# A change to a kernel

A Trainium2 kernel in raw Bass. Each change is traced through the code before it is run; then its result is given, and at the end why.

## The inputs

From the reference program:

~~~python
kernel_name = 'mk_adaln_d1_jaxref_r4_dd7f69'
_drawn_inputs = setup_inputs
def setup_inputs(seed: int=0):
    np.random.seed(seed)
    _w = jnp.asarray
    def _L0_attn_setup():
        import jax, jax.numpy as jnp
        import numpy as np
        BH = 32
        BW = 32
        key = jax.random.key(seed)
        k1, k2, k3, k4 = jax.random.split(key, 4)
        B, S, K, N = (2, 512, 1024, 1024)
        data = jax.random.normal(k1, (B, S, K), dtype=jnp.float32)
        weight = jax.random.normal(k2, (N, K), dtype=jnp.float32) * 0.02
        bias = jax.random.normal(k3, (N,), dtype=jnp.float32) * 0.02
        Nb, Kb = (N // BH, K // BW)
        block_on = jax.random.uniform(k4, (Nb, Kb)) < 0.3
        mask = jnp.repeat(jnp.repeat(block_on, BH, axis=0), BW, axis=1).astype(jnp.int32)
        return {'data': data, 'mask': mask, 'weight': weight, 'bias': bias}
    _L0_attn_in = _L0_attn_setup()
    def _L0_ffn_setup():
        import jax, jax.numpy as jnp
        import numpy as np
        D_MODEL = 1024
        D_FF = 2752
        def _dequant_matmul(x, w_int, s):
            w = w_int.astype(jnp.float32) * s
            return x @ w.T
        key = jax.random.key(seed)
        ks = jax.random.split(key, 7)
        x = jax.random.normal(ks[0], (4, 512, D_MODEL), dtype=jnp.float32)
        gate_w = jax.random.randint(ks[1], (D_FF, D_MODEL), -128, 128, dtype=jnp.int32)
        up_w = jax.random.randint(ks[2], (D_FF, D_MODEL), -128, 128, dtype=jnp.int32)
        down_w = jax.random.randint(ks[3], (D_MODEL, D_FF), -128, 128, dtype=jnp.int32)
        gate_s = jax.random.uniform(ks[4], (D_FF, 1), dtype=jnp.float32) * 0.01
        up_s = jax.random.uniform(ks[5], (D_FF, 1), dtype=jnp.float32) * 0.01
        down_s = jax.random.uniform(ks[6], (D_MODEL, 1), dtype=jnp.float32) * 0.01
        return {'x': x, 'gate_w': gate_w, 'gate_s': gate_s, 'up_w': up_w, 'up_s': up_s, 'down_w': down_w, 'down_s': down_s}
    _L0_ffn_in = _L0_ffn_setup()
    _L0_c = _w((lambda *s: np.random.randn(*s).astype(np.float32) * 0.05)(1, 1024))
    _L0_wmod = _w((lambda *s: np.random.randn(*s).astype(np.float32) * 0.05)(1024, 6 * 1024) * 1024 ** (-0.5))
    _d = {'L0_attn_data': _L0_attn_in['data'], 'L0_attn_mask': _L0_attn_in['mask'], 'L0_attn_weight': _L0_attn_in['weight'], 'L0_attn_bias': _L0_attn_in['bias'], 'L0_ffn_gate_w': _L0_ffn_in['gate_w'], 'L0_ffn_gate_s': _L0_ffn_in['gate_s'], 'L0_ffn_up_w': _L0_ffn_in['up_w'], 'L0_ffn_up_s': _L0_ffn_in['up_s'], 'L0_ffn_down_w': _L0_ffn_in['down_w'], 'L0_ffn_down_s': _L0_ffn_in['down_s'], 'L0_c': _L0_c, 'L0_wmod': _L0_wmod}
    _x0 = _d['L0_attn_data']
    _d['L0_attn_data'] = jax.random.normal(jax.random.fold_in(jax.random.key(seed), 1), (1, 2048, 1024), dtype=_x0.dtype)
    del _x0
    return _d
def setup_inputs(seed=0):
    import zlib
    import numpy as np
    out = dict(_drawn_inputs(seed))
    spreads = {}
    factors = {'L0_attn_bias': 7.937}
    for name, (base, spread) in spreads.items():
        noise = np.random.default_rng([zlib.crc32(name.encode()), seed]).standard_normal(out[name].shape)
        drawn = base * np.exp(spread * noise) if base else spread * noise
        out[name] = jnp.asarray(drawn.astype(out[name].dtype))
    for name, factor in factors.items():
        out[name] = (out[name] * factor).astype(out[name].dtype)
    return out
~~~

## The kernel

This version passes the check below. Parts that the changes do not touch are left out, as marked.

~~~python
from contextlib import ExitStack
import concourse.bass as bass
from concourse import mybir
F32 = mybir.dt.float32
F16 = mybir.dt.float16
I32 = mybir.dt.int32
ALU = mybir.AluOpType
ACT = mybir.ActivationFunctionType
AXX = mybir.AxisListType.X
P = 128
EPS = 1e-5
GATE_FLOOR = 0.25
def adaln_kernel(nc, data, mask, weight, bias, gate_w, gate_s, up_w, up_s, down_w, down_s, c_in, wmod, out):
    T, D = data.shape[1], data.shape[2]
# ... lines 15 to 19 left out
    NT = T // P
    H = 512
    FT = F // P
# ... lines 23 to 25 left out
    assert FL == P // 2 and NF % 2 == 0 and D == 2 * H and KA == KT * Q
    BT = H // P
    NB = T // H
# ... lines 29 to 33 left out
    LO = 2048.0
# ... lines 35 to 37 left out
    x1_d = nc.dram_tensor("x1_scratch", (NT, P, D), F32).ap()
    h_d = nc.dram_tensor("h_scratch", (NT, P, 2 * D), F16).ap()
    h_blk = h_d.rearrange("(b t) p e -> b p t e", t=BT)
# ... lines 41 to 47 left out
    with ExitStack() as ctx:
        ctx.enter_context(nc.allow_non_contiguous_dma(reason="the scales of the weights, once, 22 KB"))
        def sem(name):
            return ctx.enter_context(nc.semaphore(name))
        wgu = ctx.enter_context(nc.sbuf_tensor("wgu", [P, FT * 2 * D + D], F16))
        wgu_u = wgu[:, :].rearrange("p (u e) -> p u e", e=D)
        gbs = ctx.enter_context(nc.sbuf_tensor("gbs", [P, D], F32))
# ... lines 55 to 76 left out
        NS = 3
        stg = [carve(0, 4 * D, I32) for _ in range(NS)]
        trn = [carve(0, 4 * D, I32) for _ in range(NS)]
        h2 = carve(1, 2 * 2 * H * NF, F16).rearrange("p (s c t) -> p s c t", s=2, c=NF)
        wd = carve(1, 2 * NF * D, F16).rearrange("p (c d) -> p c d", c=NF)
        hT_in = carve(1, 2 * 2 * D * BT, F16).rearrange("p (t e) -> p t e", t=BT)
        hT = hT_in.rearrange("p t (s c k) -> p s c t k", s=2, c=KT)
        stage1 = top[1]
        io = [carve(1, 4 * H) for _ in range(4)]
        tmp = carve(1, 4 * H)
# ... lines 87 to 92 left out
        silu = carve(1, 4 * H)
# ... lines 94 to 97 left out
        PIECE = KT * H
        mp = [pre[:, 8192 + PIECE * k:8192 + PIECE * (k + 1)] for k in range(NM)]
        mp.append(pre[:, 8192 - PIECE:8192])
        mp += [work[:, (NF * s + 4) * H // 2:(NF * s + 4) * H // 2 + PIECE] for s in range(2)]
# ... lines 102 to 106 left out
        acc = [acc_a, hf, acc_a, hf, acc_a, gbs[:, :]]
# ... lines 108 to 132 left out
        pA = ctx.enter_context(nc.psum_tensor("pA", [P, 4, H], F32))
        pB = ctx.enter_context(nc.psum_tensor("pB", [P, 4, H], F32))
        z1T, z2T = pB[:, 0:2, :], pB[:, 2:4, :]
        colp = pB[:, 2, 0:2 * KT]
        colp2 = pA[:, 1, 0:2 * KT]
        sump = [bank[:, 0:QB * KT] for bank in (pA[:, 2], pA[:, 3], pA[:, 1], pB[:, 3])]
        rowp = [pB[:, 2:4, :].rearrange("p h n -> p (h n)"),
                pB[:, 0:2, :].rearrange("p h n -> p (h n)")]
# ... lines 141 to 149 left out
        piece_scaled = sem("piece_scaled")
# ... lines 151 to 162 left out
        gb_ready = sem("gb_ready")
# ... lines 164 to 175 left out
        xg_ready = sem("xg_ready")
# ... lines 177 to 184 left out
        unit_loaded = [sem(f"unit_loaded{k}") for k in range(NS)]
        unit_turned = sem("unit_turned")
# ... lines 187 to 190 left out
        ht_loaded = sem("ht_loaded")
# ... lines 192 to 195 left out
        down_done = sem("down_done")
        down_read = sem("down_read")
        tmp_ready = sem("tmp_ready")
        scaled = sem("scaled")
        res_ready = sem("res_ready")
        x1_loaded = [sem(f"x1_loaded{k}") for k in range(4)]
# ... lines 202 to 209 stand in the diff
        assert GU % 2 == 0 and (ND - 1) % GU == 0
        def dn_unit(j, i):
            return GU // FC * j + i // FC, i % FC
        primed = (h2_done, res_ready, dn_turned, dn_cast, down_read)
        PRIMED = 1
        NCONST = 12
        block = ctx.enter_context(nc.Block())
        class Tile:
            def __init__(self, j, o):
                self.j, self.o = j, o
                self.n, self.half, self.par = 2 * j + o, j + o // 2, o % 2
            def __add__(self, d):
                return Tile(self.j, self.o + d)
        LAST = NT - 1
        FIRST_LOOPED, PAIRS = 5, (NT - 8) // 2
        def static(t, lo, hi):
            return not isinstance(t.n, int) or lo <= t.n <= hi
        def each_tile(eng, step, first=0):
            for i in range(first, FIRST_LOOPED):
                step(Tile(0, i))
            with eng.Fori(0, PAIRS) as j:
                step(Tile(j, FIRST_LOOPED))
                step(Tile(j, FIRST_LOOPED + 1))
            for i in range(FIRST_LOOPED + 2 * PAIRS, NT + 1):
                step(Tile(0, i))
        def units(t):
            if static(t, 2, LAST):
# ... lines 237 to 244 stand in the diff
            return {0: [], 1: [], 2: [], 3: [Tile(0, 0)], 4: [Tile(0, 1), Tile(0, 2)]}.get(t.n if isinstance(t.n, int) else None, [t + (-2)])
        def mask_quarter(eng, q):
            w = wst[q % 2].rearrange("p (b i) -> p b i", i=Q)
            bits = msum[q].rearrange("p (b o) -> p b o", o=1).to_broadcast([P, QB * KT, Q])
            eng.tensor_tensor(w, w, bits, ALU.mult).then_inc(w_masked[q % 2], 1)
        def halves_of(v, h, src):
            if v in (2, 5):
                return [(acc[v][:, h * H:(h + 1) * H], src)]
# ... lines 253 to 255 left out
        def wait_summed(eng, m):
            if m in DVE_SUMMED:
                eng.wait_ge(dve_summed, DVE_SUMMED[m])
            else:
                eng.wait_ge(pool_summed, POOL_SUMMED[m])
        @block.sync
        def _(sp):
            def load_x(t):
                sp.dma_start(xt[t.par], x_v[t.n]).then_inc(x_loaded[t.par], 16)
            def load_piece(m):
                if NM <= m < 3 * NM:
                    wait_summed(sp, m - NM)
                elif m == 3 * NM:
# ... lines 269 to 276 stand in the diff
                    for a in range(A):
                        rows = slice(Q * a, Q * (a + 1))
                        if isinstance(c, int) and c == FT:
                            for gg in range(2):
                                sp.dma_start(dst[rows, 2 * gg:2 * gg + 2], gu_l[gg][a]).then_inc(unit_loaded[s], 16)
                        else:
                            sp.dma_start(dst[rows], gu_v[g][c, a]).then_inc(unit_loaded[s], 16)
# ... lines 284 to 297 left out
            load_x(Tile(0, 0))
            load_piece(0)
            load_piece(1)
            load_x(Tile(0, 1))
# ... lines 302 to 310 left out
            for i in range(2):
                sp.wait_ge(x_copied, i + 1)
                sp.wait_ge(z_done[0], i + 1)
                load_x(Tile(0, i + 2))
            for m in range(6, 10):
                load_piece(m)
            def step(t):
                if static(t, 1, LAST - 3):
                    sp.wait_ge(z_done[0], t.n + 2)
                    sp.wait_ge(xg_ready, t.n + 2)
# ... lines 321 to 334 stand in the diff
            load_piece(11)
            sp.wait_ge(t_done[0], NT)
            sp.dma_start(ds, down_s.rearrange("n o -> o n").to_broadcast([P, D])).then_inc(ds_loaded, 16)
            sp.wait_ge(unit_cast, NU)
            def load_dn(j, i):
                dq, fq = dn_unit(j, i)
                if not isinstance(j, int) or j or i >= 2:
                    sp.wait_ge(dn_turned, GU * j + i - 1 + PRIMED)
# ... lines 343 to 345 left out
            with sp.Fori(0, ND // GU) as j:
                for i in range(GU):
                    load_dn(j, i)
            sp.wait_ge(dn_turned, ND - 1 + PRIMED)
# ... lines 350 to 352 left out
            sp.wait_ge(dn_cast, ND + PRIMED)
            G = 2 * BT
            def load_x1(b, g):
                if not isinstance(b, int) or b or g >= 4:
                    sp.wait_ge(res_stored[g % 4], 32 * b + 16 * (g // 4))
                sp.dma_start(io[g % 4], x1_d[BT * b + g // 2, :, (g % 2) * H:(g % 2 + 1) * H])\
                  .then_inc(x1_loaded[g % 4], 16)
            def store_block(b, last):
                for k in range(2):
                    sp.wait_ge(x1_stored[k], 16 * NT // 2)
                for g in range(4):
                    load_x1(b, g)
                if not last:
# ... lines 366 to 372 stand in the diff
                      .then_inc(res_stored[g % 4], 16)
                    if g < 4:
                        load_x1(b, g + 4)
            store_block(0, False)
            with sp.Fori(1, NB - 1) as b:
                store_block(b, False)
            store_block(NB - 1, True)
            for k in range(4):
                sp.wait_ge(res_stored[k], 16 * (2 * NT // 4))
        @block.gpsimd
        def _(pool):
# ... lines 384 to 397 left out
            for k, s in enumerate(primed):
                pool.memset(spare[:, k:k + 1], 0.0).then_inc(s, PRIMED)
# ... lines 400 to 405 left out
            def rstd_of(L, n):
                pool.wait_ge(mv_done[L], n + 1)
                pool.tensor_tensor(ve[L], mv[L][:, 1:2], eps, ALU.add).then_inc(ve_done[L], 1)
                pool.wait_ge(ve_done[L], n + 1)
                pool.tensor_tensor(rstd[L], ve[L], mhalf, ALU.pow).then_inc(rstd_done[L], 1)
            def add_bias(t):
                pool.wait_ge(x_loaded[t.par], 16 * t.half + 16)
                pool.tensor_tensor(xg[t.par], xt[t.par], gab, ALU.add).then_inc(xg_ready, 1)
            rstd_of(0, 0)
            pool.tensor_copy(xg[0], xt[0]).then_inc(x_copied, 1)
# ... lines 416 to 422 stand in the diff
                n = KT // 2
                while n > 1:
                    link(pool.tensor_tensor(w[:, 0:n], w[:, 0:n], w[:, n:2 * n], ALU.add))
                    n //= 2
# ... lines 427 to 432 stand in the diff
                mask_quarter(pool, q)
            def lo_part(r):
                pool.wait_ge(hi_ready, r.n + 1)
                pool.tensor_tensor(hs[r.par][:, 1, :], hf, hs[r.par][:, 0, :], ALU.subtract).then_inc(lo_ready, 1)
                pool.wait_ge(lo_ready, r.n + 1)
# ... lines 438 to 448 stand in the diff
                    pool.wait_ge(ga_ready, 1)
                    pool.wait_ge(x_copied, 2)
                    for i in range(2):
                        pool.tensor_tensor(xg[i], xg[i], gab, ALU.add).then_inc(xg_ready, 1)
                for r in trailing(t):
                    lo_part(r)
                if static(t, 0, LAST):
                    rstd_of(1, t.n)
                    pool.wait_ge(x1_ready, t.n + 1)
                if static(t, 0, LAST - 2):
                    add_bias(t + 2)
                if static(t, 0, LAST):
# ... lines 461 to 476 stand in the diff
            act.wait_ge(c_loaded, 16)
            act.activation(csil, cvec, ACT.Silu).then_inc(silu_c_done, 1)
            def scale_right(v):
                m = 2 * v + 1
                act.wait_ge(piece_loaded[SLOT[m]], PIECE_COUNT[m])
                w = mp[SLOT[m]].rearrange("p (t n) -> p t n", t=KT)
                for t in range(KT):
                    last = act.activation(w[:, t], w[:, t], ACT.Copy, scale=csil[:, t:t + 1])
# ... lines 485 to 490 stand in the diff
            act.wait_ge(cols1_ready, 2)
            def shift_scale(dst, src, L):
                for c in range(KT):
                    last = act.activation(dst[:, c, :], src[:, c, :], ACT.Identity,
                                          scale=colm[:, (2 * L + 1) * KT + c:(2 * L + 1) * KT + c + 1],
                                          bias=colm[:, 2 * L * KT + c:2 * L * KT + c + 1])
# ... lines 497 to 500 left out
            def turn_out(t):
                act.wait_ge(t_done[0], t.n + 1)
                if static(t, 2, NT):
                    act.wait_ge(attn_done, t.n - 1)
                shift_scale(hT1[t.par], z1T_c, 0).then_inc(hT1_ready, 1)
            turn_out(Tile(0, 0))
            act.dma_start(gab, bias.rearrange("(o n) -> o n", o=1).to_broadcast([P, D])).then_inc(bias_loaded, 16)
            for s_in, s_col, r in ((gate_s, sgs, 0), (up_s, sus, P // 2)):
                for a in range(A):
# ... lines 510 to 517 stand in the diff
                act.wait_ge(t_done[1], r.n + 1)
                if static(r, 1, NT):
                    act.wait_ge(lo_ready, r.n)
                shift_scale(hf_c, z2T_c, 1).then_inc(hf_ready, 1)
                act.wait_ge(hf_ready, r.n + 1)
                if static(r, 2, NT):
                    act.wait_ge(h_stored[r.par], 16 * r.half)
                act.activation(hs[r.par][:, 0, :], hf, ACT.Copy).then_inc(hi_ready, 1)
            def step(t):
                tile = t.n if isinstance(t.n, int) else None
                if static(t, 0, LAST - 1):
                    turn_out(t + 1)
                if tile in (1, 2):
                    scale_right(tile + 2)
                if tile == 2:
# ... lines 533 to 541 stand in the diff
                    second_input(Tile(0, 2))
                    wait_summed(act, 9)
                    cast_units(t)
                else:
# ... lines 546 to 551 stand in the diff
                act.wait_ge(h2_done, n + PRIMED)
                act.activation(silu, pA[:, 2 * k, :], ACT.Silu, scale=sgs[:, bass.ds(c, 1)]).then_inc(silu_done, 1)
                act.wait_ge(h2_done, n + 1 + PRIMED)
                act.activation(h2[:, 0, c, :], pA[:, 2 * k + 1, :], ACT.Copy, scale=1.0 / LO).then_inc(h2hi_done, 1)
            def last_tile_out(n):
                k, lo_h, up_h = 2 * ((NF - 1) % 2), slice(0, FL), slice(FL, P)
                act.wait_ge(gu_done, n + 1)
                act.wait_ge(h2_done, n + PRIMED)
                act.activation(silu[up_h], pA[lo_h, k, :], ACT.Silu, scale=sgs[lo_h, FT:NF]).then_inc(silu_done, 1)
                act.wait_ge(h2_done, n + 1 + PRIMED)
                act.activation(h2[lo_h, 0, FT, :], pA[up_h, k, :], ACT.Copy, scale=1.0 / LO)
                act.activation(h2[up_h, 0, FT, :], pA[up_h, k, :], ACT.Copy, scale=1.0 / LO).then_inc(h2hi_done, 1)
            def dn_out(j, i):
                dq, fq = dn_unit(j, i)
                act.wait_ge(dn_turned, GU * j + i + 1 + PRIMED)
                dst = wd[:, CF * fq:CF * (fq + 1), bass.ds(P * dq, P)]
                act.activation(dst, dtrn.rearrange("p (c d) -> p c d", c=CF), ACT.Copy).then_inc(dn_cast, 1)
            def last_dn_out():
                act.wait_ge(dn_turned, ND + PRIMED)
                act.activation(wd[0:FL, FT, :], dlast_trn[0:FL, :], ACT.Copy)
                act.activation(wd[FL:P, FT, :], dlast_trn[FL:P, :], ACT.Copy, scale=1.0 / LO).then_inc(dn_cast, 1)
            def out_half(q, k):
                act.wait_ge(down_done, q + 1)
                act.wait_ge(res_ready, q + PRIMED)
                act.activation(tmp, pB[:, 2 * k, :], ACT.Copy).then_inc(tmp_ready, 1)
            def down_out(b):
                with act.Fori(0, BT) as ts:
                    for k in range(2):
                        out_half(2 * BT * b + 2 * ts + k, k)
            tile_out(0, 0, 0)
            second_input(Tile(0, LAST))
            tile_out(1, 1, 1)
            for k in range(2):
                act.wait_ge(x1_stored[k], 16 * NT // 2)
                act.wait_ge(h_stored[k], 16 * NT // 2)
            act.wait_ge(gb_ready, 1)
            with act.Fori(0, ND // GU) as j:
                i = 0
                for k, count in enumerate(UNITS_AFTER):
                    tile_out(4 * j + 2 + k, 4 * j + 2 + k, k % 2)
                    for _ in range(count):
                        dn_out(j, i)
# ... lines 594 to 601 stand in the diff
                with act.Fori(0, FT // 2) as j:
                    for k in range(2):
                        tile_out(NF * b + 2 * j + k, 2 * j + k, k)
                tile_out(NF * b + FT - 1, FT - 1, 0)
                last_tile_out(NF * b + FT)
                down_out(b)
        @block.tensor
        def _(pe):
            def transpose(L, t):
# ... lines 611 to 613 left out
                if static(t, 1, NT):
# ... lines 615 to 618 left out
            def attend(t, h, ks=range(KT)):
                if h == 0:
                    pe.wait_ge(hT1_ready, t.n + 1)
                    if static(t, 2, NT):
                        pe.wait_ge(pair_free, t.n - 1)
                for c in ks:
                    last = pe.matmul(pA[:, 2 * t.par + h, :], hT1[t.par][:, c, :], wT[:, c, h * H:(h + 1) * H],
# ... lines 626 to 634 left out
            def gate_row(v, dst):
                for h in range(2):
                    wait_summed(pe, 2 * v + h)
                for h in range(2):
                    last = pe.matmul(dst[:, h * H:(h + 1) * H], two.to_broadcast([P, P]), acc[v][:, h * H:(h + 1) * H],
# ... lines 640 to 645 left out
            transpose(0, Tile(0, 0))
# ... lines 647 to 652 left out
            attend(Tile(0, 0), 0, range(KT // 2))
            mask_total_of(2)
            mask_total_of(3)
            transpose(0, Tile(0, 1))
            attend(Tile(0, 0), 0, range(KT // 2, KT))
            attend(Tile(0, 1), 0)
            for k in range(2):
                pe.wait_ge(w_turned[k], 2)
            attend(Tile(0, 0), 1)
            gate_row(2, rowp[0])
            transpose(0, Tile(0, 2))
            attend(Tile(0, 1), 1)
            def step(t):
                tile = t.n if isinstance(t.n, int) else None
                if static(t, 0, LAST):
                    attend(t, 0)
                if static(t, 0, LAST - 1):
                    transpose(0, t + 1)
                if tile == 4:
                    transpose(1, Tile(0, 1))
# ... lines 673 to 676 left out
                if static(t, 0, LAST):
                    attend(t, 1)
                if tile == 3:
                    pe.wait_ge(pair_free, 3)
                    for v in (3, 4):
                        columns(v, colp2[:, KT * (v - 3):KT * (v - 2)])
                if tile == 4:
# ... lines 684 to 690 stand in the diff
                        for s in range(2):
                            last = pe.matmul(pA[:, 2 * k + g, :], wgu_u[:, 2 * c + g, P * kc:P * (kc + 1)], hT[:, s, kc],
                                             start=(kc == 0 and s == 0), stop=(kc == KT - 1 and s == 1))
                last.then_inc(gu_done, 1)
            def last_gate_up(n):
                pe.wait_ge(pair_free, NT + n - 1)
# ... lines 697 to 701 left out
            def down(b, ts, k):
                q = 2 * BT * b + 2 * ts + k
                pe.wait_ge(pair_free, NT + NF * b + FT)
                for c in range(FT):
                    for s in range(2):
                        pe.matmul(pB[:, 2 * k + s, :], h2[:, s, c, bass.ds(P * ts, P)], wd[:, c, k * H:(k + 1) * H],
                                  start=(c == 0), stop=(c == FT - 1 and s == 1))
                pe.wait_ge(pair_free, NT + NF * b + NF)
                pe.matmul(pB[:, 2 * k, :], h2[:, 0, FT, bass.ds(P * ts, P)], wd[:, FT, k * H:(k + 1) * H],
                          start=False, stop=True).then_inc(down_done, 1)
                pe.wait_ge(down_read, q + PRIMED)
            def ffn_block(b, first):
                pe.wait_ge(unit_cast, NU)
                if first:
# ... lines 716 to 723 stand in the diff
                last_gate_up(NF * b + FT)
                pe.wait_ge(hf_ready, NT)
                pe.wait_ge(gb_ready, 1)
                pe.wait_ge(dn_cast, ND + PRIMED)
                with pe.Fori(0, BT) as ts:
                    for k in range(2):
                        down(b, ts, k)
            ffn_block(0, True)
            with pe.Fori(1, NB) as b:
                ffn_block(b, False)
        @block.vector
        def _(dve):
# ... lines 736 to 741 left out
            def stats(L, n, src):
                for h in range(2):
                    dve.bn_stats(bnst[L][:, 6 * h:6 * h + 6], src[:, h * H:(h + 1) * H])
                dve.drain()
                dve.bn_aggr(mv[L], bnst[L]).then_inc(mv_done[L], 1)
            def normalise(L, t):
                z, src = ((z1, xt[t.par]), (z2, x1[t.par]))[L]
                dve.wait_ge(rstd_done[L], t.n + 1)
                if static(t, 1, NT):
                    dve.wait_ge(t_done[L], t.n)
                dve.tensor_scalar(z.rearrange("p (c a i) -> p a c i", c=KT, a=A),
                                  src.rearrange("p (a c i) -> p a c i", c=KT, a=A),
                                  mv[L][:, 0:1], rstd[L], ALU.subtract, ALU.mult).then_inc(z_done[L], 1)
# ... lines 755 to 758 left out
            def residual(t):
                dve.wait_ge(attn_done, t.n + 1)
                if static(t, 2, NT):
                    dve.wait_ge(x1_stored[t.par], 16 * t.half)
                ps = pA[:, 2 * t.par:2 * t.par + 2, :].rearrange("p h n -> p (h n)")
                dve.tensor_tensor(x1[t.par], ps, ga, ALU.mult).then_inc(pair_free, 1)
                dve.wait_ge(pair_free, t.n + 1)
                dve.wait_ge(xg_ready, t.n + 1)
# ... lines 767 to 774 stand in the diff
                        dve.wait_ge(unit_cast, u - NS + 1)
                    dve.transpose(trn[s].rearrange("p (c b i) -> p c b i", c=KT, b=A),
                                  stg[s].rearrange("p (b c i) -> p c b i", b=A, c=KT)).then_inc(unit_turned, 1)
            def clamp_gate(dst, tmp_row, src):
                link(dve.tensor_scalar(tmp_row, src, 0.0, -0.5, ALU.is_ge, ALU.add))
                link(dve.tensor_scalar(dst.bitcast(I32), src.bitcast(I32), 0x7FFFFFFF, None, ALU.bitwise_and))
                link(dve.scalar_tensor_tensor(out=dst, in0=dst, scalar=2 * GATE_FLOOR, in1=tmp_row,
                                              op0=ALU.max, op1=ALU.mult))
            def sum_half(v, h):
                m = 2 * v + h
                dve.wait_ge(piece_loaded[SLOT[m]], PIECE_COUNT[m])
                if v in (2, 3, 4):
                    dve.wait_ge(acc_used, v - 1)
                w = mp[SLOT[m]].rearrange("p (t n) -> p t n", t=KT)
                link(*[dve.tensor_scalar(dst, src, csil[:, 0:1], None, ALU.mult) for dst, src in halves_of(v, h, w[:, 0])])
                for t in range(1, KT):
                    sums = [dve.scalar_tensor_tensor(out=dst, in0=src, scalar=csil[:, t:t + 1], in1=dst,
                                                     op0=ALU.mult, op1=ALU.add) for dst, src in halves_of(v, h, w[:, t])]
                    if t < KT - 1:
                        link(*sums)
                for i in sums:
                    i.then_inc(dve_summed, 1)
            def mask_sums(q):
                dve.wait_ge(m_loaded[q % 2], A * 16 * (q // 2 + 1))
                dve.tensor_reduce(msum[q], mst[q % 2].rearrange("p (b i) -> p b i", i=Q), AXX, ALU.add)\
                   .then_inc(mask_summed, 1)
            dve.wait_ge(consts_set, NCONST)
            norm1(Tile(0, 0))
# ... lines 803 to 810 stand in the diff
            def turn_quarter(q):
                dve.wait_ge(w_masked[q % 2], q // 2 + 1)
                dve.transpose(wT[:, :, QB * Q * q:QB * Q * (q + 1)].rearrange("p c (b i) -> p c b i", i=Q),
                              wst[q % 2].rearrange("p (b c i) -> p c b i", b=QB, c=KT)).then_inc(w_turned[q % 2], 1)
            for pair in range(NQ // 2):
                even, odd = 2 * pair, 2 * pair + 1
# ... lines 817 to 825 left out
            for h in range(2):
                sum_half(2, h)
            def gate_a():
# ... lines 829 to 831 left out
                dve.tensor_tensor(gab, gab, ga, ALU.mult).then_inc(ga_ready, 1)
                dve.wait_ge(ga_ready, 1)
            def scales():
                dve.wait_ge(acc_used, 5)
                dve.wait_ge(scales_loaded, 16 * 2 * (A + 1))
                s_b, one_cb = colm[:, 2 * KT:3 * KT], colm[:, 3 * KT:4 * KT]
                link(dve.tensor_copy(s_b, colp2[:, 0:KT]))
                dve.tensor_scalar(one_cb, colp2[:, KT:2 * KT], 1.0, None, ALU.add).then_inc(cols2_copied, 1)
                dve.wait_ge(cols2_copied, 1)
                for k, v in enumerate((one_cb, s_b, sgs, sus)):
                    m = mag[:, 0:v.shape[1]]
                    link(dve.scalar_tensor_tensor(out=m, in0=v, scalar=-1.0, in1=v, op0=ALU.mult, op1=ALU.max))
                    dve.tensor_reduce(bmx[:, k:k + 1], m, AXX, ALU.max).then_inc(bounds_in, 1)
                    dve.wait_ge(bounds_in, k + 1)
                dve.wait_ge(bounds_out, 1)
                b1, g1, p1, s1, i1, b2, u2, p2, s2, i2 = (sc[:, k:k + 1] for k in range(10))
                def power(bound, p, s, inv):
                    link(dve.tensor_scalar(bound, bound, 2.0 ** -60, 2.0 ** 60, ALU.max, ALU.min))
                    link(dve.tensor_scalar(p.bitcast(I32), bound.bitcast(I32), 0x7F800000, None, ALU.bitwise_and))
                    link(dve.tensor_scalar(s.bitcast(I32), p.bitcast(I32), -1.0, float((2 * 127 + 14) << 23),
                                           ALU.mult, ALU.add))
                    link(dve.tensor_scalar(inv, p, 2.0 ** -14, None, ALU.mult))
                link(dve.tensor_scalar(b1, bma[:, 0:1], bma[:, 1:2], float(D) ** 0.5, ALU.add, ALU.mult))
                link(dve.tensor_scalar(g1, b1, float(D) ** 0.5 * W_MAX, None, ALU.mult))
                power(b1, p1, s1, i1)
                link(dve.tensor_scalar(u2, g1, bma[:, 3:4], None, ALU.mult))
                link(dve.tensor_scalar(b2, g1, bma[:, 2:3], u2, ALU.mult, ALU.mult))
                power(b2, p2, s2, i2)
                link(dve.tensor_scalar(s2, s2, LO, None, ALU.mult))
                link(dve.tensor_scalar(sgs, sgs, i1, None, ALU.mult))
                link(dve.tensor_scalar(sus, sus, i1, s2, ALU.mult, ALU.mult))
                dve.tensor_scalar(one_cb, one_cb, s1, None, ALU.mult).then_inc(cols2_ready, 1)
                dve.tensor_scalar(s_b, s_b, s1, None, ALU.mult).then_inc(cols2_ready, 1)
            def gate_b():
                dve.wait_ge(acc_used, 6)
                clamp_gate(gbs[:, :], sgn, rowp[1])
                dve.wait_ge(ds_loaded, 16)
                dve.scalar_tensor_tensor(out=gbs[:, :], in0=gbs[:, :], scalar=sc[:, 9:10], in1=ds,
                                         op0=ALU.mult, op1=ALU.mult).then_inc(gb_ready, 1)
# ... lines 871 to 891 stand in the diff
            each_tile(dve, step)
            def tile_out(n, c, k):
                dve.wait_ge(silu_done, n + 1)
                up = pA[:, 2 * k + 1, :]
                dve.scalar_tensor_tensor(out=up, in0=up, scalar=sus[:, bass.ds(c, 1)], in1=silu, op0=ALU.mult, op1=ALU.mult)\
                   .then_inc(h2_done, 1)
                dve.wait_ge(h2_done, n + 1 + PRIMED)
                dve.wait_ge(h2hi_done, n + 1)
                dve.scalar_tensor_tensor(out=h2[:, 1, c, :], in0=h2[:, 0, c, :], scalar=-LO, in1=up,
                                         op0=ALU.mult, op1=ALU.add).then_inc(pair_free, 1)
            def last_tile_out(n):
# ... lines 903 to 905 left out
                dve.scalar_tensor_tensor(out=up, in0=up, scalar=sus[up_h, FT:NF], in1=silu[up_h], op0=ALU.mult,
                                         op1=ALU.mult).then_inc(h2_done, 1)
                dve.wait_ge(h2_done, n + 1 + PRIMED)
                dve.wait_ge(h2hi_done, n + 1)
                dve.scalar_tensor_tensor(out=h2[up_h, 0, FT, :], in0=h2[up_h, 0, FT, :], scalar=-LO, in1=up,
                                         op0=ALU.mult, op1=ALU.add).then_inc(pair_free, 1)
            def turn_dn(j, i):
                v = GU * j + i
                dve.wait_ge(dn_loaded[i % 2], A * 16 * (GU // 2 * j + i // 2 + 1))
                dve.wait_ge(dn_cast, v + PRIMED)
# ... lines 916 to 926 stand in the diff
            tile_out(1, 1, 1)
            gate_b()
            with dve.Fori(0, ND // GU) as j:
                i = 0
                for k, count in enumerate(UNITS_AFTER):
                    tile_out(4 * j + 2 + k, 4 * j + 2 + k, k % 2)
                    for _ in range(count):
                        turn_dn(j, i)
# ... lines 935 to 944 stand in the diff
                with dve.Fori(0, FT // 2) as j:
                    for k in range(2):
                        tile_out(NF * b + 2 * j + k, 2 * j + k, k)
                tile_out(NF * b + FT - 1, FT - 1, 0)
                last_tile_out(NF * b + FT)
                down_out(b)
# ... lines 951 to 967 left out
~~~

## The check

Each version is built for the chip and then run in the instruction-level simulator with its race detector on. The run must end, and the outputs must be finite and agree with the reference within bounds. A version can fail by a data race, a semaphore race, a deadlock, NaN or inf, wrong values, a read of memory that it has not written, or a refusal by the build. The simulator fills memory that was never written with NaN and refuses most reads of bytes that still belong to an earlier tile.

## Change 1, to the kernel above

~~~diff
--- before.py
+++ after.py
@@ -202,8 +202,8 @@
         res_stored = [sem(f"res_stored{k}") for k in range(4)]
         SLOT = [0, 1, 2] * 3 + [3, 4, 5]
         PIECE_COUNT = [16 * (m // NM + 1) for m in range(3 * NM)] + [16] * 3
-        DVE_SUMMED = {0: 2, 2: 4, 3: 6, 4: 7, 5: 8, 6: 10, 8: 12, 10: 13, 11: 14}
-        POOL_SUMMED = {1: 2, 7: 4, 9: 6}
+        DVE_SUMMED = {0: 2, 2: 4, 4: 5, 5: 6, 6: 8, 8: 10, 10: 11, 11: 12}
+        POOL_SUMMED = {1: 2, 3: 4, 7: 6, 9: 8}
         UNIT_INC = 16 * A
         ND = FC * (D // P) + 1
         GU = sum(UNITS_AFTER)
@@ -237,8 +237,7 @@
                 for s in range(NS):
                     r = NS * (t.o - 2) + s
                     yield s, 2 * NS * t.j + r, NS * t.j + r // 2, r % 2
-            if not static(t, 0, LAST - 1) and static(t, 0, LAST):
-                yield 0, NS * (NT - 2), FT, 0
+        LAST_UNIT = [(0, 2 * FT, FT, 0)]
         NU = 2 * FT + 1
         assert NS * (NT - 2) == 2 * FT
         def trailing(t):
@@ -269,8 +268,8 @@
                     sp.wait_ge(mask_summed, NQ)
                 dst = mp[SLOT[m]].rearrange("p (t n) -> p t n", t=KT)
                 sp.dma_start(dst, mod_v[:, :, m * H:(m + 1) * H]).then_inc(piece_loaded[SLOT[m]], 16)
-            def load_units(t):
-                for s, u, c, g in units(t):
+            def load_units(t, todo=None):
+                for s, u, c, g in todo or units(t):
                     if static(t, 3, NT):
                         sp.wait_ge(unit_turned, u - NS + 1)
                     dst = stg[s].rearrange("p (b k) -> p b k", b=A)
@@ -321,14 +320,20 @@
                     load_x(t + 3)
                 if static(t, 1, LAST - 1):
                     load_units(t + 1)
+                if isinstance(t.n, int) and t.n == LAST:
+                    load_units(t, LAST_UNIT)
             each_tile(sp, step, 1)
-            def load_h(b):
-                sp.dma_start(hT_in, h_blk[b].rearrange("p t e -> p t e")).then_inc(ht_loaded, 16)
-            sp.wait_ge(unit_turned, NU)
-            sp.wait_ge(xg_ready, NT)
+            def load_h(b, ts):
+                for t in ts:
+                    sp.dma_start(hT_in[:, t], h_blk[b, :, t]).then_inc(ht_loaded, 16)
             for k in range(2):
                 sp.wait_ge(h_stored[k], 16 * (BT // 2))
-            load_h(0)
+            sp.wait_ge(xg_ready, NT)
+            load_h(0, [0])
+            sp.wait_ge(unit_turned, NU - 1)
+            load_h(0, [2, 3])
+            sp.wait_ge(unit_turned, NU)
+            load_h(0, [1])
             sp.wait_ge(attn_done, NT)
             sp.wait_ge(z_done[0], NT)
             load_piece(10)
@@ -366,7 +371,7 @@
                     sp.wait_ge(gu_done, NF * b + NF)
                     for k in range(2):
                         sp.wait_ge(h_stored[k], 16 * NT // 2)
-                    load_h(b + 1)
+                    load_h(b + 1, range(BT))
                 for g in range(G):
                     sp.wait_ge(res_ready, G * b + g + 1 + PRIMED)
                     sp.dma_start(out_v[BT * b + g // 2, :, (g % 2) * H:(g % 2 + 1) * H], io[g % 4])\
@@ -416,7 +421,7 @@
             rstd_of(0, 1)
             pool.tensor_copy(xg[1], xt[1]).then_inc(x_copied, 1)
             def sum_right(v):
-                pool.wait_ge(piece_scaled, {0: 1, 3: 2, 4: 3}[v])
+                pool.wait_ge(piece_scaled, {0: 1, 1: 2, 3: 3, 4: 4}[v])
                 if v in (3, 4):
                     pool.wait_ge(acc_used, v - 1)
                 w = mp[SLOT[2 * v + 1]].rearrange("p (t n) -> p t n", t=KT)
@@ -427,6 +432,7 @@
                 for (dst, a), (_, b) in zip(halves_of(v, 1, w[:, 0]), halves_of(v, 1, w[:, 1])):
                     pool.tensor_tensor(dst, a, b, ALU.add).then_inc(pool_summed, 1)
             sum_right(0)
+            sum_right(1)
             for q in range(0, NQ, 2):
                 pool.wait_ge(mask_bits, q + 1)
                 pool.wait_ge(w_loaded[0], A * 16 * (q // 2 + 1))
@@ -438,11 +444,11 @@
                 pool.dma_start(h_d[r.n], hs[r.par].rearrange("p s e -> p (s e)")).then_inc(h_stored[r.par], 16)
             def step(t):
                 tile = t.n if isinstance(t.n, int) else None
+                if static(t, 0, LAST - 2):
+                    rstd_of(0, t.n + 2)
                 if tile == 3:
                     pool.wait_ge(bounds_in, 4)
                     pool.partition_all_reduce(bma, bmx, P, bass.bass_isa.ReduceOp.max).then_inc(bounds_out, 1)
-                if static(t, 0, LAST - 2):
-                    rstd_of(0, t.n + 2)
                 if tile in (1, 2):
                     sum_right(tile + 2)
                 if tile == 0:
@@ -461,16 +467,6 @@
                     pool.dma_start(x1_d[t.n], x1[t.par]).then_inc(x1_stored[t.par], 16)
             each_tile(pool, step)
             lo_part(Tile(0, LAST))
-            def finish(q, k, loaded):
-                pool.wait_ge(down_read, q + 1 + PRIMED)
-                pool.tensor_tensor(tmp, tmp, gbs[:, (k % 2) * H:(k % 2 + 1) * H], ALU.mult).then_inc(scaled, 1)
-                pool.wait_ge(scaled, q + 1)
-                pool.wait_ge(x1_loaded[k], loaded)
-                pool.tensor_tensor(io[k], tmp, io[k], ALU.add).then_inc(res_ready, 1)
-            pool.wait_ge(gb_ready, 1)
-            with pool.Fori(0, 2 * NB) as r:
-                for k in range(4):
-                    finish(4 * r + k, k, 16 * r + 16)
         @block.scalar
         def _(act):
             act.wait_ge(consts_set, NCONST)
@@ -485,6 +481,7 @@
                 last.then_inc(piece_scaled, 1)
             act.wait_ge(silu_c_done, 1)
             scale_right(0)
+            scale_right(1)
             act.wait_ge(acc_used, 2)
             act.activation(colm[:, 0:KT], colp[:, 0:KT], ACT.Copy).then_inc(cols1_ready, 1)
             act.activation(colm[:, KT:2 * KT], colp[:, KT:2 * KT], ACT.Copy, bias=1.0).then_inc(cols1_ready, 1)
@@ -510,8 +507,8 @@
                     src = s_in[FA * a:FA * (a + 1), :].rearrange("(c i) o -> i (c o)", i=Q)
                     act.dma_start(s_col[Q * a:Q * (a + 1), 0:FT], src).then_inc(scales_loaded, 16)
                 act.dma_start(s_col[r:r + FL, FT:NF], s_in[FT * P:F, :]).then_inc(scales_loaded, 16)
-            def cast_units(t):
-                for s, u, c, g in units(t):
+            def cast_units(t, todo=None):
+                for s, u, c, g in todo or units(t):
                     act.wait_ge(unit_turned, u + 1)
                     act.activation(wgu_u[:, 2 * c + g, :], trn[s], ACT.Copy).then_inc(unit_cast, 1)
             def second_input(r):
@@ -533,9 +530,9 @@
                     for k in range(2):
                         act.wait_ge(w_turned[k], NQ // 2)
                 elif tile == 3:
-                    cast_units(Tile(0, 2))
                     act.wait_ge(cols2_ready, 2)
                     second_input(Tile(0, 0))
+                    cast_units(Tile(0, 2))
                 elif tile == 4:
                     second_input(Tile(0, 1))
                     cast_units(Tile(0, 3))
@@ -546,6 +543,8 @@
                     cast_units(t)
                     for r in trailing(t):
                         second_input(r)
+                    if tile == LAST:
+                        cast_units(t, LAST_UNIT)
             each_tile(act, step)
             def tile_out(n, c, k):
                 act.wait_ge(gu_done, n + 1)
@@ -594,8 +593,8 @@
                         i += 1
             for c in range(4 * (ND // GU) + 2, FT - 1):
                 tile_out(c, c, c % 2)
+            last_dn_out()
             tile_out(FT - 1, FT - 1, 0)
-            last_dn_out()
             last_tile_out(FT)
             down_out(0)
             with act.Fori(1, NB) as b:
@@ -684,7 +683,7 @@
                     transpose(1, Tile(0, 2))
             each_tile(pe, step, 2)
             def gate_up(b, n, c, k):
-                pe.wait_ge(ht_loaded, 16 * b + 16)
+                pe.wait_ge(ht_loaded, 16 * BT * b + 16 * BT)
                 pe.wait_ge(pair_free, NT + n - 1)
                 for g in range(2):
                     for kc in range(KT):
@@ -716,8 +715,10 @@
                     gate_up(b, 0, 0, 0)
                     transpose(1, Tile(0, LAST))
                     gate_up(b, 1, 1, 1)
+                    gate_up(b, 2, 2, 0)
                     gate_row(5, rowp[1])
-                with pe.Fori(1 if first else 0, FT // 2) as j:
+                    gate_up(b, 3, 3, 1)
+                with pe.Fori(2 if first else 0, FT // 2) as j:
                     for k in range(2):
                         gate_up(b, NF * b + 2 * j + k, 2 * j + k, k)
                 gate_up(b, NF * b + FT - 1, FT - 1, 0)
@@ -767,8 +768,8 @@
                 dve.tensor_tensor(x1[t.par], x1[t.par], xg[t.par], ALU.add).then_inc(x1_ready, 1)
                 dve.wait_ge(x1_ready, t.n + 1)
                 stats(1, t.n, x1[t.par])
-            def turn_units(t):
-                for s, u, c, g in units(t):
+            def turn_units(t, todo=None):
+                for s, u, c, g in todo or units(t):
                     dve.wait_ge(unit_loaded[s], UNIT_INC * (t.n - 1) if not (isinstance(c, int) and c == FT)
                                 else UNIT_INC * (NT - 2) + 2 * UNIT_INC)
                     if static(t, 3, NT):
@@ -803,8 +804,7 @@
             dve.wait_ge(silu_c_done, 1)
             sum_half(0, 0)
             norm1(Tile(0, 1))
-            for h in range(2):
-                sum_half(1, h)
+            sum_half(1, 0)
             def mask_of(q):
                 dve.wait_ge(mask_total, q + 1)
                 dve.tensor_scalar(msum[q], sump[q], 0.0, None, ALU.is_gt).then_inc(mask_bits, 1)
@@ -871,21 +871,24 @@
             def step(t):
                 tile = t.n if isinstance(t.n, int) else None
                 late_units = tile in (2, 3, 4)
-                if tile == 3:
-                    scales()
                 if not late_units:
                     turn_units(t)
                 if static(t, 0, LAST - 2):
                     norm1(t + 2)
+                if tile == 3:
+                    scales()
+                    turn_units(Tile(0, 2))
                 if tile == 0:
                     gate_a()
                 if tile == 2:
                     sum_half(4, 0)
                 if static(t, 1, NT):
                     normalise(1, t + (-1))
+                if tile == LAST:
+                    turn_units(t, LAST_UNIT)
                 if static(t, 0, LAST):
                     residual(t)
-                if late_units:
+                if tile in (3, 4):
                     turn_units(t)
                 if tile == 1:
                     sum_half(3, 0)
@@ -916,11 +919,17 @@
                 dve.transpose(dtrn.rearrange("p (c b i) -> p c b i", c=CF, b=A),
                               dstg[i % 2].rearrange("p (b c i) -> p c b i", b=A, c=CF)).then_inc(dn_turned, 1)
             def down_out(b):
-                with dve.Fori(0, BT) as ts:
-                    for k in range(2):
-                        dve.wait_ge(tmp_ready, 2 * BT * b + 2 * ts + k + 1)
-                        dve.scalar_tensor_tensor(out=tmp, in0=pB[:, 2 * k + 1, :], scalar=1.0 / LO, in1=tmp,
+                with dve.Fori(0, BT // 2) as r:
+                    for k in range(4):
+                        q = 2 * BT * b + 4 * r + k
+                        dve.wait_ge(tmp_ready, q + 1)
+                        dve.scalar_tensor_tensor(out=tmp, in0=pB[:, 2 * (k % 2) + 1, :], scalar=1.0 / LO, in1=tmp,
                                                  op0=ALU.mult, op1=ALU.add).then_inc(down_read, 1)
+                        dve.wait_ge(down_read, q + 1 + PRIMED)
+                        dve.tensor_tensor(tmp, tmp, gbs[:, (k % 2) * H:(k % 2 + 1) * H], ALU.mult).then_inc(scaled, 1)
+                        dve.wait_ge(scaled, q + 1)
+                        dve.wait_ge(x1_loaded[k], 32 * b + 16 * r + 16)
+                        dve.tensor_tensor(io[k], tmp, io[k], ALU.add).then_inc(res_ready, 1)
             sum_half(5, 0)
             tile_out(0, 0, 0)
             sum_half(5, 1)
@@ -935,10 +944,10 @@
                         i += 1
             for c in range(4 * (ND // GU) + 2, FT - 1):
                 tile_out(c, c, c % 2)
-            tile_out(FT - 1, FT - 1, 0)
             dve.wait_ge(dn_loaded[0], A * 16 * (ND // 2 + 1))
             dve.wait_ge(dn_cast, ND - 1 + PRIMED)
             dve.transpose(dlast_trn, dlast).then_inc(dn_turned, 1)
+            tile_out(FT - 1, FT - 1, 0)
             last_tile_out(FT)
             down_out(0)
             with dve.Fori(1, NB) as b:
~~~

### Trace

1. The diff in order.
- `DVE_SUMMED`/`POOL_SUMMED`: m=3 moves from DVE to Pool.
- `units`: unit 42 leaves for `LAST_UNIT`; `load_units`, `turn_units` and `cast_units` take `todo`.
- SP: `LAST_UNIT` is loaded in step LAST; `load_h` is split into four DMAs with staged waits, and `ht_loaded` now counts 64 per block.
- Pool: `sum_right(1)` is added, `rstd_of(0, ...)` moves above the all-reduce, and `finish` is removed.
- ACT: `scale_right(1)` is added, casts of tile 2 move behind `second_input(0)`, and `last_dn_out` moves up.
- PE: the `ht_loaded` threshold changes, and `gate_up` 2 and 3 surround `gate_row(5)`.
- DVE: `sum_half(1, 1)` is removed, `scales` follows `norm1`, tile 2's units are turned in step 3, the last unit is turned in step 15, `down_out` absorbs `finish`, and the `dlast` transpose moves up.

2. Sum counts. DVE issues m=0 (2), 2 (4), 4 (5), 5 (6), 6 (8), 8 (10), 10 (11), 11 (12), since v=2 and v=5 give one destination. This equals the new table. Pool issues v=0,1,3,4 right halves: 2, 4, 6, 8. `piece_scaled` thresholds 1, 2, 3, 4 follow ACT's order. Piece 3 is in slot 0 at count 32. SP's load of it waits for sum 0, which DVE makes before `norm1(1)`. Piece 6 waits for `pool_summed >= 4`, so slot 0 is not overwritten early. Could `sum_right(1)` stall Pool ahead of the masks in a cycle? Old DVE needed piece 3 before any mask work too, so piece 3 cannot depend on the masks, and the count closes.

3. Early tiles. At DVE step 3, `norm1(5)` needs x tile 5. SP step 2 issues `load_x(t + 3)` before `load_units(3)`, the latter being blocked on `unit_turned >= 1`. It also needs `rstd_of(0, 5)`, which Pool now does before `wait_ge(bounds_in, 4)`. Without that move the two engines would wait on each other; with it, `scales` then supplies the bounds. `acc_used >= 5` comes from PE step 3, which needs `pair_free >= 3`, given by `residual(2)`.

4. Then DVE turns units 0..2, with no cast wait, and reaches `normalise(1, 2)`, needing `t_done[1] >= 2`. PE's `transpose(1, Tile(0, 1))` is in step 4, after `transpose(0, 5)`, which needs `norm1(5)`: done. The reader of z2T is `second_input(0)`, which needs only `cols2_ready` from `scales` and the first transpose. The turn of units 3..5 at the end of step 3 waits `unit_cast >= 1..3`; ACT casts these after `second_input(0)`. SP loads units 3..5 once units 0..2 are turned. Step 4 runs the same way: `second_input(1)` precedes `cast_units(3)`. No cycle remains.

5. Does `second_input(0)` overwrite `hf` while it is accumulator v=3? `cols2_ready` follows `acc_used >= 5`, so columns 3 and 4 are read. The cast at tile 4 reaches the piece holding m=9 and still follows `wait_summed(act, 9)`, now Pool count 8, which is the right number.

6. Last unit. NT=16, FT=21, units 0..41 in tiles 2..15. SP step 15 waits `unit_turned >= 40`, so unit 39 has left slot 0. DVE's threshold is 14 + 2 increments of `UNIT_INC`; slot 0 got 14 loads plus the doubled pair. DVE waits `unit_cast >= 40`; ACT step 15 starts with units 39..41, and its step 14 needs only DVE steps up to 14. `normalise(1, 14)` needs `t_done[1] >= 14`, from PE's trailing work (partly left out), which does not use unit 42. ACT casts unit 42 after `second_input(13)`, giving `unit_cast` 43 = NU for PE.

7. `load_h`. `hT_in[:, t]` and `h_blk[b, :, t]` are both [128, 2048] fp16. Four DMAs give 64; PE waits `64*b + 64`, a full total, so an intermediate count misleads nobody. The Trainium skill's DMA page says only the full increment means landed. Tiles 0..3 are in DRAM by `h_stored[k] >= 32`. Does the early slot 0 write land on live bytes? `carve` and what precedes `stg` are left out. In phase 1, h2 and wd take 45056 B each, so hT slots start at 90112, 94208, 98304 and 102400. The staged waits match `stg[0..2]` on slots 1, 2, 3, and units 40, 41 are done at count 42, unit 42 at 43. For slot 0, SP has already passed `unit_turned >= 40`, which on in-order DVE lies behind `norm1(15)`, plus `xg_ready >= 16`. The alignment itself cannot be confirmed from the printed lines, but nothing contradicts it.

8. PE order. `gate_up` 2 waits `pair_free >= 17`, from DVE's `tile_out(0)`. `gate_row(5)` then needs `sum_half(5, 1)`, next on DVE. `gate_up` 3 needs 18, from `tile_out(1)`, before DVE blocks in `gate_b` on `acc_used >= 6`, already given. The loop from j=2 covers 4..19, then 20, then the half tile. `gate_row` writes pB banks 0-1 while `gate_up` uses pA, so banks are apart.

9. Last down weights. DVE finishes `tile_out` 19, waits for the loaded data and ND-1 casts, and transposes. ACT has given those casts in its loop and then waits `dn_turned >= ND + 1`. Both engines moved the pair to the same position, so no crossing wait appears.

10. `down_out`. q = 8b + 4r + k matches ACT's 8b + 2ts + k'. Bank `2 * (k % 2) + 1` and gbs half `k % 2` agree. `x1_loaded[k]` at 32b + 16r + 16 gives 16, 32 in block 0, then 48, 64: two loads per block. Each read of tmp is behind a wait on `down_read` or `scaled`. ACT overwrites tmp only at `res_ready >= q + 1`, after DVE's add. SP stores on `res_ready` and reloads on `res_stored`.

11. Two removed or moved waits. Pool's `gb_ready` wait is gone, and gbs is now read by DVE, its writer. The Trainium skill's Vector page says program order alone is not safe for a read after write. Here PE and ACT wait `gb_ready` first, and `tmp_ready` comes after those, so the write is complete. `res_ready` is primed by Pool and then incremented by DVE; ACT's first wait for 1 precedes `tmp_ready`, without which DVE cannot increment, so the two increments are ordered.

12. All counts and cycles close. The riskiest new access is the early DMA into `hT_in[:, 0]`, covered by `sp.wait_ge(xg_ready, NT)` with the earlier `unit_turned` wait, subject to the unseen layout. The forecast is a pass.

Verdict before the run: it passes the check (chance of passing: 84 in 100).

### Result

The version passed the check.

## Why change 1 passed

A near version deadlocked:

~~~text
DeadlockException: Deadlock detected!
simulate(): machine quiescent with 11 timeline(s) still parked — deadlock:
  Core 0: DVE waits for PL, PL waits for DVE.
  The program has branches, so an instruction said to be still to come may never run.
  Core 0: DVE is stuck at I-4060 (EventSemaphore, just before kernel.py:753): rstd_done0 (Sem142) is 5 and must be >= 6. PL I-849 (TensorTensor, kernel.py:415) would add 1, but comes 3 instructions after I-845, where PL is stuck; 4 more instructions would add to it.
[cut]
~~~

From that version to this one:

~~~diff
--- before.py
+++ after.py
@@ -445,9 +445,9 @@
             def step(t):
                 tile = t.n if isinstance(t.n, int) else None
+                if static(t, 0, LAST - 2):
+                    rstd_of(0, t.n + 2)
                 if tile == 3:
                     pool.wait_ge(bounds_in, 4)
                     pool.partition_all_reduce(bma, bmx, P, bass.bass_isa.ReduceOp.max).then_inc(bounds_out, 1)
-                if static(t, 0, LAST - 2):
-                    rstd_of(0, t.n + 2)
                 if tile in (1, 2):
                     sum_right(tile + 2)
~~~

The likeliest place to break is DVE step 3. There `norm1(t + 2)` for tile 5 now stands before `scales()`. Its `dve.wait_ge(rstd_done[L], t.n + 1)` needs 6, and only `scales()` raises `bounds_in` to the 4 that Pool awaits. The passing version puts `rstd_of(0, t.n + 2)` ahead of `pool.wait_ge(bounds_in, 4)`. Pool therefore delivers tile 5's rstd before it blocks, DVE goes on to `scales()`, and the all-reduce can then run and raise `bounds_out`.

The near version has the two Pool blocks the other way round. Its message matches. DVE is stuck with `rstd_done0` at 5 where 6 is needed. Pool is stuck at I-845, and its I-849, which would add the missing 1, comes three instructions later. The message does not print I-845's semaphore; it is likely the `bounds_in` wait, since that stands ahead of `rstd_of` in the order that differs. The other half of the cycle is in DVE's program order: the increments of `bounds_in` come after the stuck `norm1(5)`.

The deciding rule comes from the code and the message: each queue stops at an unmet wait, so an increment placed behind that wait cannot free the peer that must satisfy it.

On a chip. No chip run of this version is shown, and a pass in the simulator leaves that open.

The trace in hindsight. The forecast was right. Step 3 decided it: it named the Pool move as what prevents the mutual wait, which the near run confirms. Step 10 has a false phrase: "Each read of tmp is behind a wait on `down_read` or `scaled`". The first read, in `scalar_tensor_tensor`, is behind `tmp_ready`; only the next two are behind those semaphores, so its conclusion stands. Step 12 ranks the early `hT_in[:, 0]` load as riskiest, though the near run broke at step 3's spot. Step 5 (the cast reaching m=9's piece), step 6 (PE's trailing work) and step 7 (slot 0 and `stg` alignment) rested on left-out lines. The result settles these only for the checker.

To carry over. When a wait on one engine is moved ahead of the code that feeds a peer, check that the peer issues the awaited increment before its own wait for that later code.
